# A change to a kernel

A Trainium2 kernel in raw Bass. Each change is traced through the code before it is run; then its result is given, and at the end why.

## The inputs

The reference program's inputs, by name, type and shape:

~~~text
L0_attn_x: float32 [2, 1024, 128]
L0_attn_Wq: float32 [128, 128]
L0_attn_bq: float32 [128]
L0_attn_Wk: float32 [128, 1024]
L0_attn_bk: float32 [1024]
L0_attn_Wv: float32 [128, 1024]
L0_attn_bv: float32 [1024]
L0_attn_Wo: float32 [1024, 128]
L0_attn_bo: float32 [128]
L0_attn_Wc: float32 [8, 64]
L0_ffn_group_centroids: float32 [8, 128]
L0_ffn_expert_centroids: float32 [32, 128]
L0_ffn_bias: float32 [32]
L0_ffn_wg: float32 [32, 128, 256]
L0_ffn_wu: float32 [32, 128, 256]
L0_ffn_wd: float32 [32, 256, 128]
L0_ffn_sg: float32 [128, 256]
L0_ffn_su: float32 [128, 256]
L0_ffn_sd: float32 [256, 128]
~~~

## The kernel

This version passes the check below. Parts that the changes do not touch are left out, as marked.

~~~python
from contextlib import ExitStack
import concourse.bass as bass
from concourse import mybir
F32 = mybir.dt.float32
F32R = mybir.dt.float32r
BF16 = mybir.dt.bfloat16
U32 = mybir.dt.uint32
I32 = mybir.dt.int32
ALU = mybir.AluOpType
ACT = mybir.ActivationFunctionType
AX = mybir.AxisListType
P = 128
B, T, D = 2, 1024, 128
NT = B * T // P
HT = T // P
E, G, K = 32, 8, 4
EG = E // G
KG = G // 2
HID = 256
HC = HID // P
CAP = int(B * T / E * K * 1.25)
PAIR = 2 * CAP
PT = PAIR // P
NPAIR = E // 2
SLOTS = E * CAP
SKIP = 2 * SLOTS
DX = D + 8
X_TOK, X_EXP = D, D + 1
RES = K * B * T
LAYER = 2 * RES
OUTSTANDING = 1
NH, LAT, HD = 16, 64, 8
HG = 4
NG = NH // HG
RW = 32
R0 = 2
VW = LAT + 1
SCALE = 1.0 / 8.0
NEG = -1.0e30
C_ID, C_TRI, C_CS, C_ONE, C_I8, C_I32 = 0, 128, 256, 384, 512, 520
C_SQ, C_LQ, C_SK, C_LK, C_S2, C_L2, C_EPS = 552, 553, 554, 555, 556, 557, 558
C_TOK, C_EID, C_K, C_N = 560, 576, 581, 585
ROWS = [(i, c, min(512, (i + 1) * P) if c == 0 else (i - 3) * P) for i in range(HT) for c in range(1 + i // 4)]
NS = 2 * len(ROWS)
CHUNKS = [(j, j * P, 512 - j * P, 0) for j in range(4)] + \
         [(j, max(512, j * P), 1024 - max(512, j * P), 1) for j in range(8)]
NC = len(CHUNKS)
SLOT = HG * NC
LAG = 3
DIAG = [n for n, (j, t0, w, _) in enumerate(CHUNKS) if t0 == j * P]
AT_QK, AT_SPLIT, AT_COMB, AT_TR, AT_CNT, AT_SLOTS, AT_S0 = 0, 2, 3, 11, 7, 9, 18
AT_MAX, AT_MT, AT_QC = AT_S0 + NS, AT_S0 + NS + 2, AT_S0 + NS + 3
G_COMB, G_LN1, G_ROUTE = 0, 1, NG
G_SCAT = (NG + 1, NG + 2)
LAST = [(0, 1), (1, 3), (3, 6), (6, 8)]
LAST_PE = 6
ROUTES = [(0, 0, HT // 2), (0, HT // 2, HT), (1, 0, HT), (0, 0, HT), (1, 0, HT // 2), (1, HT // 2, HT)]
L1 = 3
def score_bank(f):
    return {1: 4, 3: 2, 5: 4}.get(f, 6)
def program(nc, x, Wq, bq, WkT, bk, Wv, bv, Wo, bo, WcT, gcen, ecen, ebias, wg, wu, wd, sg, su, sd, consts, out):
    xbuf = nc.dram_tensor("xbuf", [SLOTS, DX], F32).ap()
    ybuf = nc.dram_tensor("ybuf", [RES, D], F32).ap()
    x_t = x.rearrange("b (n p) d -> p (b n) d", p=P)
    out_t = out.rearrange("b (n p) d -> p (b n) d", p=P)
    with ExitStack() as ctx:
        def sb(name, shape, dt=F32):
            return ctx.enter_context(nc.sbuf_tensor(name, shape, dt))
        def sem(name):
            return ctx.enter_context(nc.semaphore(name))
        PS = ctx.enter_context(nc.psum_tensor("PS", [P, 8, 512], F32))
        def flat(b0, n):
            return PS[:, b0:b0 + n, :].rearrange("p b n -> p (b n)")
        cst = sb("cst", [P, C_N])
        identb = sb("identb", [P, P], BF16)
        trib = sb("trib", [P, P], BF16)
        onesb = sb("onesb", [P, P], BF16)
        causS = sb("causS", [P, P], BF16)
        xs = sb("xs", [P, NT, D])
        xn = sb("xn", [P, NT, DX])
        xnT = sb("xnT", [P, NT * P])
        cen = sb("cen", [G + E, D])
        cenn = sb("cenn", [G + E, D])
        cenT = sb("cenT", [P, G + E])
        csq = sb("csq", [G + E, 4])
        ebb = sb("ebb", [P, E])
        st = sb("st", [P, HT, 6])
        mv = sb("mv", [P, HT, 2])
        std = sb("std", [P, HT])
        rstd = sb("rstd", [P, HT])
        dev = sb("dev", [P, HT])
        table = sb("table", [1, 16])
        rn = sb("rn", [P, HT])
        gs = sb("gs", [P, HT, G])
        es = sb("es", [P, HT, E])
        v8 = sb("v8", [P, HT, 8])
        i8 = sb("i8", [P, HT, 8], U32)
        idf = sb("idf", [P, HT, K])
        eif = sb("eif", [P, HT, K])
        gm = sb("gm", [P, HT, G])
        pen = sb("pen", [P, HT, G])
        mk = sb("mk", [P, HT, E])
        sel = sb("sel", [P, NT, E], BF16)
        gd = sb("gd", [P, 2, HT, K])
        ge = sb("ge", [P, 2, HT, K])
        gsum = sb("gsum", [P, HT])
        pos = sb("pos", [P, HT * K])
        over = sb("over", [P, HT * K])
        keep = sb("keep", [P, HT * K])
        slf = sb("slf", [P, HT * K])
        gate = sb("gate", [P, 2, HT * K])
        sidx = sb("sidx", [P, 2, HT * K], I32)
        eid = sb("eid", [P, PT])
        hit = sb("hit", [P, PT, K])
        kth = sb("kth", [P, PT])
# ... lines 116 to 122 left out
        wo_in = sb("wo_in", [P, 8, D])
        wcT = sb("wcT", [P, 2, HD])
        bk2 = sb("bk2", [P, 8, 2])
        bvc = sb("bvc", [P, 8])
        bor = sb("bor", [1, D])
        brow = sb("brow", [1, D])
        bq2 = sb("bq2", [2, NH, HD])
        wqx = sb("wqx", [P, NH, RW])
        wkx = sb("wkx", [P, NH, RW])
        bqf = sb("bqf", [2, NH, RW])
        bkf = sb("bkf", [2, NH, RW])
        bqs = sb("bqs", [2, NH * RW])
        bqx = sb("bqx", [2, NH * RW], F32R)
        bkx = sb("bkx", [2, NH * RW], F32R)
        ones2 = sb("ones2", [2, 512], F32R)
        Qn = sb("Qn", [P, T], F32R)
        Kn = sb("Kn", [P, T], F32R)
        Qc = [sb(f"Qc{i}", [P, T], F32R) for i in range(2)]
        Kz = [sb(f"Kz{i}", [P, HG, T], F32R) for i in range(2)]
        mxp = sb("mxp", [P, HT, 2, HG])
        mxm = sb("mxm", [P, HT, HG])
        M = sb("M", [P, HT, HG, RW])
        pT = sb("pT", [P, 4, 512])
        rec = sb("rec", [P, 2, 4, 1])
        area_o = sb("area_o", [P, HT * NH * LAT])
        area_v = sb("area_v", [P, HT * NH * VW + P - VW])
        def parts(area, first, *shapes):
            views, at = [], first
            for shape, pattern, sizes in shapes:
                v = area[:, at:at + shape]
                views.append(v.rearrange(pattern, **sizes) if pattern else v)
                at += shape
            assert at <= area.shape[1]
            return views
        os_ = area_o[:].rearrange("p (i n) -> p i n", i=HT)
        vs = area_v[:, 0:HT * NH * VW].rearrange("p (j h l) -> p j h l", j=HT, h=NH)
        half = ("p (c n) -> p c n", dict(c=HC))
        sil0, sil1, hb0, hb1 = parts(area_o, 0, *[(HC * 512, *half)] * 4)
        sil, hb = [sil0, sil1], [hb0, hb1]
        xeT0, xeT1 = parts(area_o, 4 * HC * 512, *[(PAIR, None, None)] * 2)
        xeT = [xeT0, xeT1]
        rows = (PAIR, "p (t d) -> p t d", dict(d=D))
        xrows = (PT * DX, "p (t d) -> p t d", dict(d=DX))
        yo0, yo1 = parts(area_o, 4 * HC * 512 + 2 * PAIR, rows, rows)
        yo = [yo0, yo1]
        yh, = parts(area_o, 0, (HT * K * D, "p (t k d) -> p t k d", dict(t=HT, k=K)))
        wkT, = parts(area_o, 0, (NH * LAT, None, None))
        wide = (2 * HID, "p (a n) -> p a n", dict(a=2))
        deep = (2 * HC * D, "p (a c n) -> p a c n", dict(a=2, c=HC))
        wgt0, wgt1, wut0, wut1, wdt0, wdt1, xe0, xe1 = parts(
            area_v, 0, wide, wide, wide, wide, deep, deep, xrows, xrows)
        wgt, wut, wdt, xe = [wgt0, wgt1], [wut0, wut1], [wdt0, wdt1], [xe0, xe1]
        oh, pc, geq = parts(yg[:].rearrange("p t k d -> p (t k d)"), 0, *[(HT * K * E, "p (n e) -> p n e", dict(e=E))] * 2,
                            (HT * KG * G, "p (n e) -> p n e", dict(e=G)))
        yT = parts(area_v, 0, (T, None, None), (T, None, None))
        s_const = sem("s_const")
        s_x = sem("s_x")
        s_cen = sem("s_cen")
        s_w = sem("s_w")
        s_zero = sem("s_zero")
        s_zero1 = sem("s_zero1")
        s_fill = sem("s_fill")
        s_filly = sem("s_filly")
        s_cst = sem("s_cst")
        s_dve = sem("s_dve")
        s_act = sem("s_act")
        s_cn = sem("s_cn")
        s_cnn = sem("s_cnn")
        s_ct = sem("s_ct")
        s_ctc = sem("s_ctc")
        s_wk = sem("s_wk")
        s_ax = sem("s_ax")
        ln_stat = sem("ln_stat")
        ln_std = sem("ln_std")
        xn_ready = sem("xn_ready")
        xnT_ps = sem("xnT_ps")
        xnT_ready = sem("xnT_ready")
        sc_ready = sem("sc_ready")
        sc_read = sem("sc_read")
        sel_ready = sem("sel_ready")
        gd_ready = sem("gd_ready")
        ge_ready = sem("ge_ready")
        cum_ready = sem("cum_ready")
        slot_ready = sem("slot_ready")
        scat = sem("scat")
        sh_gu = sem("sh_gu")
        sh_sil = sem("sh_sil")
        sh_h = sem("sh_h")
        sh_y = sem("sh_y")
        sh_x = sem("sh_x")
        w_in = [sem(f"w_in{j}") for j in range(2)]
        d_in = [sem(f"d_in{j}") for j in range(2)]
        x_in = [sem(f"x_in{j}") for j in range(2)]
        xeT_ps = sem("xeT_ps")
        xeT_sb = sem("xeT_sb")
        gu_ready = sem("gu_ready")
        sil_ready = sem("sil_ready")
        h_ready = sem("h_ready")
        y_ps = sem("y_ps")
        y_sb = sem("y_sb")
        idx_step = sem("idx_step")
        y_begun = sem("y_begun")
        y_out = [sem(f"y_out{j}") for j in range(2)]
        gath = [sem(f"gath{t}") for t in range(HT)]
        gath_h = [sem(f"gath_h{q}") for q in range(len(LAST))]
        term = sem("term")
        total = sem("total")
        last_x = sem("last_x")
        comb = sem("comb")
        v_ps = sem("v_ps")
        v_a = sem("v_a")
        v_ones = sem("v_ones")
        qk_ps = sem("qk_ps")
        tq_ready = sem("tq_ready")
        qk_split = sem("qk_split")
        kz_ready = sem("kz_ready")
        s_ready = sem("s_ready")
        smax = sem("smax")
        m_ready = sem("m_ready")
        mt_ready = sem("mt_ready")
        qc_ready = sem("qc_ready")
        st_ready = sem("st_ready")
        exp_done = sem("exp_done")
        mask_done = sem("mask_done")
        pv_done = sem("pv_done")
        norm_done = sem("norm_done")
        yt_ps = sem("yt_ps")
        yt_a = sem("yt_a")
        yt_d = sem("yt_d")
        wo_ps = sem("wo_ps")
        wo_x = sem("wo_x")
        s_out = sem("s_out")
        ident = cst[:, C_ID:C_ID + P]
        block = ctx.enter_context(nc.Block())
        N_W = 13 * 16
        @block.sync
        def _(sp):
            sp.dma_start(cst[:], consts).then_inc(s_const, 16)
            for h in range(4):
                sp.dma_start(xs[:, 4 * h:4 * h + 4, :], x_t[:, 4 * h:4 * h + 4, :]).then_inc(s_x, 16)
            sp.dma_start(cen[0:G, :], gcen).then_inc(s_cen, 16)
            sp.dma_start(cen[G:G + E, :], ecen).then_inc(s_cen, 16)
            sp.dma_start(ebb[:], ebias.partition_broadcast(P)).then_inc(s_cen, 16)
            sp.wait_ge(s_zero, 2)
            zt = Kz[0][:].rearrange("p h t -> p (h t)").bitcast(F32)
            zrow = SLOTS * DX // P // 4
            xb_flat = xbuf.rearrange("(p c) d -> p (c d)", p=P)
            for k in range(4):
                sp.dma_start(xb_flat[:, k * zrow:(k + 1) * zrow], zt[:, 0:zrow]).then_inc(s_fill, 16)
            sp.dma_start(sgw[:], sg).then_inc(s_w, 16)
            sp.dma_start(suw[:], su).then_inc(s_w, 16)
            sp.dma_start(sdw[:], sd.rearrange("(c p) d -> p c d", p=P)).then_inc(s_w, 16)
            sp.dma_start(wkT, WkT).then_inc(s_w, 16)
            sp.dma_start(wq_in[:].rearrange("p h d -> p (h d)"), Wq).then_inc(s_w, 16)
            sp.dma_start(wv_in[:], Wv).then_inc(s_w, 16)
            sp.dma_start(wo_in[:], Wo.rearrange("(c p) d -> p c d", p=P)).then_inc(s_w, 16)
            for a in range(2):
                sp.dma_start(wcT[a * LAT:(a + 1) * LAT, a, :], WcT).then_inc(s_w, 16)
            sp.dma_start(bq2[:].rearrange("a h d -> a (h d)"), bq).then_inc(s_w, 16)
            sp.dma_start(bk2[:], bk).then_inc(s_w, 16)
            sp.dma_start(bvc[:], bv).then_inc(s_w, 16)
            sp.dma_start(bor[:], bo.rearrange("(a n) -> a n", a=1)).then_inc(s_w, 16)
            yb_flat = ybuf.rearrange("(p c) d -> p (c d)", p=P)
            for k in range(2):
                sp.dma_start(yb_flat[:, k * HG * T:(k + 1) * HG * T], zt).then_inc(s_filly, 16)
            def pair_in(L, n, j):
                first = isinstance(n, int)
                if first:
                    gate_up_in(n, j)
                    down_in(n, j)
                else:
                    sp.wait_ge(h_ready, n * 4 + (4 * NPAIR * L - 2))
                sp.wait_ge(scat, 64 * 16 * (L + 1))
                sp.dma_start(xe[j], xbuf[bass.ds(n * PAIR, PAIR)].rearrange("(c p) d -> p c d", p=P)).then_inc(x_in[j], 16)
                if not first:
                    gate_up_in(n, j)
                    sp.wait_ge(y_sb, n * 2 + 2 * NPAIR * L)
                    down_in(n, j)
            def gate_up_in(n, j):
                sp.dma_start(wgt[j], wg[bass.ds(n * 2, 2)].rearrange("e p h -> p e h")).then_inc(w_in[j], 16)
                sp.dma_start(wut[j], wu[bass.ds(n * 2, 2)].rearrange("e p h -> p e h")).then_inc(w_in[j], 16)
            def down_in(n, j):
                for a in range(2):
                    sp.dma_start(wdt[j][:, a], wd[bass.ds(n * 2 + a, 1)].rearrange("e (c p) d -> p (e c) d", p=P))\
                        .then_inc(d_in[j], 16)
            def expert_pairs(L):
                for j in range(2):
                    pair_in(L, j, j)
                with sp.Fori(0, NPAIR // 2 - 1) as it:
                    for j in range(2):
                        pair_in(L, it * 2 + (j + 2), j)
            def results(L, H, t):
                if t == 0:
                    for j in range(2):
                        sp.wait_ge(y_out[j], 16 * PT * NPAIR // 2 * (L + 1))
                if 2 * L + H > 0:
                    sp.wait_ge(comb, (2 * L + H - 1) * HT + t + 1)
                tile = H * HT + t
                sp.dma_start(yg[:, t], ybuf[tile * P * K:(tile + 1) * P * K].rearrange("(p k) d -> p k d", k=K))\
                    .then_inc(gath[t], 16)
            expert_pairs(0)
            for t in range(HT):
                results(0, 0, t)
            for t in range(HT):
                results(0, 1, t)
            for Gi in range(B * NG):
                sp.wait_ge(qk_split, 2 * Gi + 2)
                sp.wait_ge(s_fill, 64)
                sp.wait_ge(s_filly, 32)
                sp.wait_ge(s_zero1, 1)
                for h in range(HG):
                    sp.dma_start(Kz[Gi % 2][RW * h:RW * h + RW, h, :].bitcast(F32),
                                 Kn[RW * h:RW * h + RW, :].bitcast(F32)).then_inc(kz_ready, 16)
            sp.wait_ge(wo_x, 2 * HT)
            expert_pairs(1)
            for q, (t0, t1) in enumerate(LAST):
                for t in range(2 * q, 2 * q + 2):
                    results(1, 0, t)
                sp.dma_start(yh[:, t0:t1], ybuf[(HT + t0) * P * K:(HT + t1) * P * K]
                             .rearrange("(t p k) d -> p t k d", k=K, p=P)).then_inc(gath_h[q], 16)
            for t in (0, 1, 2, 3, 8, 9, 10, 11, 4, 5, 6, 7, 12, 13, 14, 15):
                if HT <= t < HT + LAST_PE:
                    sp.wait_ge(last_x, t - HT + 1)
                else:
                    sp.wait_ge(comb, NT + 1 + (t if t < HT else t - LAST_PE))
                sp.dma_start(out_t[:, t, :], xs[:, t, :]).then_inc(s_out, 16)
            sp.wait_ge(s_out, 16 * NT)
        @block.gpsimd
        def _(pool):
            for k, done in enumerate((s_zero, s_zero1)):
                nc.gpsimd.memset(Kz[k][:].rearrange("p h t -> p (h t)").bitcast(F32), 0.0).then_inc(done, 1)
            def scatter(L, H, lo, hi):
                pool.wait_ge(s_fill, 16 * 4)
                for t in range(lo, hi):
                    for k in range(K):
                        sent = (2 * L + H) * HT * K + t * K + k
                        if sent >= OUTSTANDING:
                            pool.wait_ge(scat, 16 * (sent - OUTSTANDING + 1))
                        scatter_one(L, H, t, k)
            def scatter_one(L, H, t, k):
                for f, route in enumerate(ROUTES):
                    if k == 0 and (L, H, t) == (f >= L1, *route[:2]):
                        pool.wait_ge(slot_ready, f + 1)
                pool.indirect_dma_start(
                    xbuf[:, :], bass.IndirectOffsetOnAxis(ap=sidx[:, H, t * K + k:t * K + k + 1], axis=0),
                    xn[:, H * HT + t, :], None, bounds_check=SLOTS - 1, oob_is_err=False).then_inc(scat, 16)
            def heads(Gi, zero):
                for n in range(SLOT):
                    N = SLOT * Gi + n
                    if n % NC in DIAG:
                        pool.wait_ge(exp_done, N + 1)
                        block_ = pT[:, N % 4, 0:P]
                        nc.gpsimd.affine_select(out=block_, in_=block_, pattern=[[1, P]], compare_op=ALU.is_ge, fill=zero,
                                                base=0, channel_multiplier=-1).then_inc(mask_done, 1)
                    elif Gi in G_SCAT:
                        tk = (Gi - G_SCAT[0]) * HG * (NC - len(DIAG)) + n // NC * (NC - len(DIAG)) + n % NC - DIAG[3] - 1
                        scatter_one(1, 0, tk // K, tk % K)
            def results(L):
                pool.wait_ge(s_filly, 32)
                if L:
                    pool.wait_ge(comb, NT)
                with pool.Fori(0, NPAIR // 2) as it:
                    for j in range(2):
                        for a, tiles in enumerate(((0, 1), (2, 3, 4))):
                            pool.wait_ge(y_sb, it * 4 + (2 * NPAIR * L + 2 * j + a + 3))
                            pool.sem_inc(y_begun, 1)
                            for t in tiles:
                                pool.indirect_dma_start(
                                    ybuf[:, :], bass.IndirectOffsetOnAxis(ap=yidx[:, j, t:t + 1], axis=0),
                                    yo[j][:, t, :], None, bounds_check=RES - 1, oob_is_err=False).then_inc(y_out[j], 16)
            scatter(0, 0, 0, HT)
            scatter(0, 1, 0, HT)
            results(0)
            zero = pool.to_reg(0.0)
            for Gi in range(B * NG):
                heads(Gi, zero)
            scatter(1, 1, 0, HT)
            results(1)
        @block.scalar
        def _(act):
            act.wait_ge(s_const, 16)
            act.wait_ge(s_cen, 48)
            nc.scalar.activation(cenn[:], cen[:], ACT.Square, accum_out=csq[:, 0:1]).then_inc(s_act, 1)
            act.wait_ge(s_act, 1)
            nc.scalar.activation(csq[:, 1:2], csq[:, 0:1], ACT.Sqrt).then_inc(s_cn, 1)
            n_tables = [0]
            def load_table(function):
                nc.scalar.activation(table[:, n_tables[0]:n_tables[0] + 1], cst[0:1, C_ONE:C_ONE + 1], function)
                n_tables[0] += 1
            def ln_std_dev(r):
                load_table(ACT.Sqrt)
                act.wait_ge(ln_stat, r + 1)
                nc.scalar.activation(std[:], mv[:, :, 1], ACT.Sqrt, bias=cst[:, C_EPS:C_EPS + 1])
                nc.scalar.activation(dev[:], mv[:, :, 1], ACT.Sqrt, scale=float(D)).then_inc(ln_std, 1)
            def ln_scaled(r, H):
                for q in range(2):
                    act.wait_ge(xnT_ps, 2 * r + q + 1)
                    nc.scalar.activation(xnT[:, H * T + 512 * q:H * T + 512 * q + 512], PS[:, q, :], ACT.Copy)\
                        .then_inc(xnT_ready, 1)
            def gates(f):
                H, a, b = ROUTES[f]
                load_table(ACT.Exp)
                act.wait_ge(gd_ready, f + 1)
                nc.scalar.activation(ge[:, H, a:b], gd[:, H, a:b], ACT.Exp).then_inc(ge_ready, 1)
            def shared(L):
                load_table(ACT.Silu)
                for q in range(4):
                    for c in range(HC):
                        n = 8 * L + 2 * q + c
                        act.wait_ge(sh_gu, n + 1)
                        if n >= 4:
                            act.wait_ge(sh_h, n - 3)
                        nc.scalar.activation(sil[q % 2][:, c, :], PS[:, 2 + c, :], ACT.Silu).then_inc(sh_sil, 1)
            def experts(L):
                turned(L, 0, 0)
                with act.Fori(0, NPAIR // 2 - 1) as it:
                    for j in range(2):
                        pair(L, it, j)
                for j in range(2):
                    pair(L, NPAIR // 2 - 1, j)
            def turned(L, it, j):
                act.wait_ge(xeT_ps, it * 2 + (NPAIR * L + j + 1))
                nc.scalar.activation(xeT[j][:], flat(0, 2)[:, 0:PAIR], ACT.Copy).then_inc(xeT_sb, 1)
            def pair(L, it, j):
                for a in range(2):
                    for c in range(HC):
                        act.wait_ge(gu_ready, it * 8 + (4 * NPAIR * L + 4 * j + 2 * a + c + 1))
                        act.wait_ge(h_ready, it * 8 + (4 * NPAIR * L + 4 * j + 2 * a + c + 1))
                        nc.scalar.activation(sil[a][:, c, 0:CAP], PS[:, 2 + c, 0:CAP], ACT.Silu).then_inc(sil_ready, 1)
                if not (isinstance(it, int) and j):
                    turned(L, it + j, 1 - j)
            def q_round(Gi):
                act.wait_ge(qk_ps, 2 * Gi + 1)
                if Gi:
                    act.wait_ge(qc_ready, Gi)
                nc.scalar.activation(Qn[:], flat(0, 2), ACT.Identity, scale=cst[:, C_SQ:C_SQ + 1]).then_inc(tq_ready, 1)
            def k_round(Gi):
                act.wait_ge(qk_ps, 2 * Gi + 2)
                if Gi:
                    act.wait_ge(kz_ready, 16 * HG * Gi)
                nc.scalar.activation(Kn[:], flat(2, 2), ACT.Identity, scale=cst[:, C_SK:C_SK + 1]).then_inc(tq_ready, 1)
            def values(b):
                if b:
                    act.wait_ge(wo_ps, HT)
                for j in range(HT):
                    if b and j == 2:
                        ln_std_dev(4)
                    if b and j == 4:
                        ln_scaled(4, 0)
                    act.wait_ge(v_ps, HT * b + j + 1)
                    nc.scalar.activation(vs[:, j, :, 0:LAT], flat(4 + 2 * (j % 2), 2).rearrange("p (h l) -> p h l", l=LAT),
                                         ACT.Copy).then_inc(v_a, 1)
            def heads(Gi):
                if Gi == G_LN1:
                    ln_std_dev(3)
                for n in range(SLOT):
                    N = SLOT * Gi + n
                    if n == AT_QK + 1 and Gi + 1 < B * NG:
                        q_round(Gi + 1)
                    if n == AT_QK + 2 and Gi + 1 < B * NG:
                        k_round(Gi + 1)
                    if n == AT_TR + 1 and Gi == G_LN1:
                        ln_scaled(3, 1)
                    if n == AT_CNT and Gi == G_ROUTE:
                        gates(L1)
                    w = CHUNKS[n % NC][2]
                    act.wait_ge(st_ready, N + 1)
                    if N >= 4:
                        act.wait_ge(pv_done, N - 3)
                    nc.scalar.activation(pT[:, N % 4, 0:w], PS[:, 4 + N % 2, 0:w], ACT.Exp).then_inc(exp_done, 1)
            def out_rows(b):
                for i in range(HT):
                    n = HT * b + i
                    act.wait_ge(yt_ps, n + 1)
                    if n >= 2:
                        act.wait_ge(wo_ps, n - 1)
                    nc.scalar.activation(yT[i % 2][:, 0:512], PS[:, 2 * (i % 2), :], ACT.Copy).then_inc(yt_a, 1)
# ... lines 500 to 516 left out
                out_rows(b)
            ln_std_dev(5)
            ln_scaled(5, 1)
            for f in (4, 5):
                gates(f)
            shared(1)
            experts(1)
            for t in range(LAST_PE + 1):
                if t < LAST_PE:
                    if t in dict(LAST):
                        act.wait_ge(gath_h[[t0 for t0, t1 in LAST].index(t)], 16)
                    for k in range(K):
                        ins = nc.scalar.activation(yh[:, t, k, :], yh[:, t, k, :], ACT.Copy,
                                                   scale=gate[:, 1, t * K + k:t * K + k + 1])
                    ins.then_inc(term, 1)
                if t:
                    act.wait_ge(total, t)
                    nc.scalar.activation(xs[:, HT + t - 1, :], PS[:, (t - 1) % 4, 0:D], ACT.Copy).then_inc(last_x, 1)
        @block.vector
        def _(dve):
            n_dve = [0]
            def link(ins):
                n_dve[0] += 1
                ins.then_inc(s_dve, 1)
                dve.wait_ge(s_dve, n_dve[0])
            tt, ts, stt = nc.vector.tensor_tensor, nc.vector.tensor_scalar, nc.vector.scalar_tensor_tensor
            nc.vector.memset(wcT[:], 0.0).then_inc(s_zero, 1)
            nc.vector.memset(M[:], 0.0)
            nc.vector.memset(mxp[:], -3.0e38)
            nc.vector.memset(wqx[:], 0.0)
            nc.vector.memset(wkx[:], 0.0)
            nc.vector.memset(bqf[:], 0.0)
            link(nc.vector.memset(bkf[:], 0.0))
            nc.vector.memset(bkf[:, :, 0:R0], 1.0)
            nc.vector.memset(ones2[:].bitcast(F32), 1.0)
            nc.vector.memset(xn[:, :, D:DX], 0.0)
            nc.vector.memset(st[:], 0.0)
            nc.vector.memset(mv[:], 0.0).then_inc(h_ready, 2)
            nc.vector.memset(rn[:], 0.0).then_inc(y_sb, 2)
            nc.vector.memset(rec[:], 0.0).then_inc(y_ps, 2)
            nc.vector.memset(gsum[:], 0.0)
            nc.vector.memset(mxm[:], 0.0)
            dve.wait_ge(s_const, 16)
            nc.vector.tensor_copy(identb[:], ident)
            nc.vector.tensor_copy(trib[:], cst[:, C_TRI:C_TRI + P])
            nc.vector.tensor_copy(onesb[:], cst[:, C_ONE:C_ONE + P])
            link(nc.vector.tensor_copy(causS[:], cst[:, C_CS:C_CS + P]))
            nc.vector.memset(rstd[:], 0.0).then_inc(s_cst, 1)
            dve.wait_ge(s_cn, 1)
            link(ts(csq[:, 2:3], csq[:, 1:2], 1e-12, None, ALU.max))
            link(nc.vector.reciprocal(csq[:, 3:4], csq[:, 2:3]))
            ts(cenn[:], cen[:], csq[:, 3:4], None, ALU.mult).then_inc(s_cnn, 1)
            dve.wait_ge(s_ct, 1)
            nc.vector.tensor_copy(cenT[:], PS[:, 6, 0:G + E]).then_inc(s_ctc, 1)
            def fold():
                dve.wait_ge(s_w, N_W)
                dve.wait_ge(s_wk, 1)
                for r in range(3):
                    c = slice(R0 + HD * r, R0 + HD * r + HD)
                    ts(wqx[:, :, c], wq_in[:], SCALE, None, ALU.mult)
                    ts(bqf[:, :, c], bq2[:], SCALE, None, ALU.mult)
                    nc.vector.tensor_copy(wkx[:, :, c], PS[:, 6, 0:P].rearrange("p (h d) -> p h d", d=HD))
                    link(nc.vector.tensor_copy(bkf[:, :, c], PS[0:2, 7, 0:P].rearrange("p (h d) -> p h d", d=HD)))
                nc.vector.tensor_copy(brow[:], PS[0:1, 7, P:2 * P])
                for src, dst in ((bqf, bqx), (bkf, bkx)):
                    f = src[:].rearrange("p h r -> p (h r)")
                    link(ts(bqs[:].bitcast(F32R), f, cst[0:2, C_S2:C_S2 + 1], None, ALU.mult))
                    link(stt(dst[:], f, cst[0:2, C_L2:C_L2 + 1], bqs[:], ALU.mult, ALU.add))
                nc.vector.memset(rstd[:], 0.0).then_inc(s_ax, 1)
            def ln(r, H):
                t0 = H * HT
                if r != 5:
                    for t in range(HT):
                        ins = nc.vector.bn_stats(st[:, t, :], xs[:, t0 + t, :])
                    link(ins)
                for t in range(HT):
                    ins = nc.vector.bn_aggr(mv[:, t, :], st[:, t, :])
                ins.then_inc(ln_stat, 1)
                dve.wait_ge(ln_std, r + 1)
                link(nc.vector.reciprocal(rstd[:], std[:]))
                link(tt(rn[:], dev[:], rstd[:], ALU.mult))
                link(ts(rn[:], rn[:], 1e-12, None, ALU.max))
                nc.vector.reciprocal(rn[:], rn[:])
                if r >= 2:
                    dve.wait_ge(scat, 64 * 16)
                for t in range(HT):
                    ts(xn[:, t0 + t, 0:D], xs[:, t0 + t, :], mv[:, t, 0:1], rstd[:, t:t + 1], ALU.subtract, ALU.mult)\
                        .then_inc(xn_ready, 1)
            def route_scores(f):
                H, a, b = ROUTES[f]
                n = b - a
                bank = score_bank(f)
                dve.wait_ge(sc_ready, f + 1)
                sc = PS[:, bank, a * (G + E):b * (G + E)].rearrange("p (t n) -> p t n", n=G + E)
                link(tt(gs[:, a:b], sc[:, :, 0:G], rn[:, a:b].unsqueeze(2).broadcast_to([P, n, G]), ALU.mult))
                tt(es[:, a:b], sc[:, :, G:G + E], rn[:, a:b].unsqueeze(2).broadcast_to([P, n, E]), ALU.mult).then_inc(sc_read, 1)
            def route_groups(f):
                H, a, b = ROUTES[f]
                n = b - a
                dve.wait_ge(sc_read, f + 1)
                link(tt(es[:, a:b], es[:, a:b], ebb[:].unsqueeze(1).broadcast_to([P, n, E]), ALU.add))
                for t in range(a, b):
                    ins = nc.vector.max(v8[:, t, :], gs[:, t, :])
                link(ins)
                for t in range(a, b):
                    ins = nc.vector.max_index(i8[:, t, :], v8[:, t, :], gs[:, t, :])
                link(ins)
                link(nc.vector.tensor_copy(idf[:, a:b], i8[:, a:b, 0:KG]))
                link(tt(geq[:, a * KG:b * KG], cst[:, C_I8:C_I8 + G].unsqueeze(1).broadcast_to([P, n * KG, G]),
                        idf[:, a:b].rearrange("p t k -> p (t k)").unsqueeze(2).broadcast_to([P, n * KG, G]), ALU.is_equal))
                link(nc.vector.tensor_reduce(gm[:, a:b], geq[:, a * KG:b * KG].rearrange("p (t k) g -> p t g k", k=KG), AX.X, ALU.add))
                ts(pen[:, a:b], gm[:, a:b], 1.0e9, -1.0e9, ALU.mult, ALU.add)
                gmf = gm[:, a:b].rearrange("p t g -> p (t g)").unsqueeze(2).broadcast_to([P, n * G, EG])
                pnf = pen[:, a:b].rearrange("p t g -> p (t g)").unsqueeze(2).broadcast_to([P, n * G, EG])
                mkf = mk[:, a:b].rearrange("p t (g e) -> p (t g) e", e=EG)
                link(tt(mkf, es[:, a:b].rearrange("p t (g e) -> p (t g) e", e=EG), gmf, ALU.mult))
                link(tt(mkf, mkf, pnf, ALU.add))
            def route_experts(f):
                H, a, b = ROUTES[f]
                n = b - a
                for t in range(a, b):
                    ins = nc.vector.max(v8[:, t, :], mk[:, t, :])
                link(ins)
                tt(gd[:, H, a:b], v8[:, a:b, 0:K], v8[:, a:b, 0:1].broadcast_to([P, n, K]), ALU.subtract).then_inc(gd_ready, 1)
                for t in range(a, b):
                    ins = nc.vector.max_index(i8[:, t, :], v8[:, t, :], mk[:, t, :])
                link(ins)
                link(nc.vector.tensor_copy(eif[:, a:b], i8[:, a:b, 0:K]))
            def route_hot(f):
                H, a, b = ROUTES[f]
                n = b - a
                link(tt(oh[:, a * K:b * K], cst[:, C_I32:C_I32 + E].unsqueeze(1).broadcast_to([P, n * K, E]),
                        eif[:, a:b].rearrange("p t k -> p (t k)").unsqueeze(2).broadcast_to([P, n * K, E]), ALU.is_equal))
                with nc.allow_low_precision("zeros and ones"):
                    nc.vector.tensor_reduce(sel[:, H * HT + a:H * HT + b, :], oh[:, a * K:b * K].rearrange("p (t k) e -> p t e k", k=K),
                                            AX.X, ALU.add).then_inc(sel_ready, 1)
            def route_slots(f):
                H, a, b = ROUTES[f]
                n = b - a
                dve.wait_ge(ge_ready, f + 1)
                link(nc.vector.tensor_reduce(gsum[:, a:b], ge[:, H, a:b], AX.X, ALU.add))
                link(nc.vector.reciprocal(gsum[:, a:b], gsum[:, a:b]))
                tt(ge[:, H, a:b], ge[:, H, a:b], gsum[:, a:b].unsqueeze(2).broadcast_to([P, n, K]), ALU.mult)
                dve.wait_ge(cum_ready, f + 1)
                cnt = PS[:, score_bank(f) + 1, (H * HT + a) * E:(H * HT + b) * E].rearrange("p (t e) -> p t e", e=E)
                link(tt(pc[:, a * K:b * K].rearrange("p (t k) e -> p t k e", k=K), oh[:, a * K:b * K].rearrange("p (t k) e -> p t k e", k=K),
                        cnt.unsqueeze(2).broadcast_to([P, n, K, E]), ALU.mult))
                link(nc.vector.tensor_reduce(pos[:, a * K:b * K], pc[:, a * K:b * K], AX.X, ALU.add))
                ts(over[:, a * K:b * K], pos[:, a * K:b * K], float(CAP), float(SKIP), ALU.is_gt, ALU.mult)
                ts(keep[:, a * K:b * K], pos[:, a * K:b * K], float(CAP), 0.5, ALU.is_le, ALU.mult)
                link(stt(slf[:, a * K:b * K], eif[:, a:b].rearrange("p t k -> p (t k)"), float(CAP), pos[:, a * K:b * K], ALU.mult, ALU.add))
                nc.vector.tensor_copy(xn[:, H * HT + a:H * HT + b, X_EXP:X_EXP + K], eif[:, a:b])
                ts(xn[:, H * HT + a:H * HT + b, X_TOK], cst[:, C_TOK + H * HT + a:C_TOK + H * HT + b],
                   float(LAYER if f >= L1 else 0), None, ALU.add)
                link(tt(gate[:, H, a * K:b * K], ge[:, H, a:b].rearrange("p t k -> p (t k)"), keep[:, a * K:b * K], ALU.mult))
                stt(sidx[:, H, a * K:b * K], slf[:, a * K:b * K], -1.0, over[:, a * K:b * K], ALU.add, ALU.add).then_inc(slot_ready, 1)
            def shared(L):
                for q in range(4):
                    for c in range(HC):
                        n = 8 * L + 2 * q + c
                        dve.wait_ge(sh_sil, n + 1)
                        if n >= 4:
                            dve.wait_ge(sh_y, (n - 4) // 2 + 1)
                        tt(hb[q % 2][:, c, :], sil[q % 2][:, c, :], PS[:, 4 + c, :], ALU.mult).then_inc(sh_h, 1)
                    if q:
                        shared_x(L, q - 1)
                shared_x(L, 3)
            def shared_x(L, q):
                dve.wait_ge(sh_y, 4 * L + q + 1)
                xq = xs[:, 4 * q:4 * q + 4, :].rearrange("p t d -> p (t d)")
                stt(xq, PS[:, 6 + q % 2, :], 0.5, xq, ALU.mult, ALU.add).then_inc(sh_x, 1)
            def result_rows(L, it, j):
                def step(i):
                    return it * 8 + (4 * NPAIR * L + 4 * j + i)
                dve.wait_ge(x_in[j], it * 16 + (16 * NPAIR // 2 * L + 16))
                tt(hit[:], xe[j][:, :, X_EXP:X_EXP + K], eid[:].unsqueeze(2).broadcast_to([P, PT, K]), ALU.is_equal)\
                    .then_inc(idx_step, 1)
                dve.wait_ge(idx_step, step(1))
                ts(eid[:], eid[:], 2.0, None, ALU.add)
                tt(hit[:], hit[:], cst[:, C_K:C_K + K].unsqueeze(1).broadcast_to([P, PT, K]), ALU.mult).then_inc(idx_step, 1)
                dve.wait_ge(idx_step, step(2))
# ... lines 698 to 704 left out
            def experts(L):
                link(nc.vector.tensor_copy(eid[:], cst[:, C_EID:C_EID + PT]))
                two_pairs(L, 0)
                with dve.Fori(0, NPAIR // 2 - 1) as it:
                    two_pairs(L, it + 1)
# ... lines 710 to 728 left out
            def combine(L, H):
                for t0 in range(0, HT, 4):
                    combine_tiles(H, yg, range(t0, t0 + 4), lambda t: dve.wait_ge(gath[t], 16 * (2 * L + H + 1)))
                dve.wait_ge(comb, HT * (2 * L + H + 1))
# ... lines 733 to 747 left out
            def qk_parts(Gi):
                for q, (dst, col) in enumerate(((Qn, C_LQ), (Kn, C_LK))):
                    dve.wait_ge(tq_ready, 2 * Gi + q + 1)
                    stt(dst[:], flat(2 * q, 2), cst[:, col:col + 1], dst[:].bitcast(F32), ALU.mult, ALU.add)\
                        .then_inc(qk_split, 1)
            def row_max(Gi, s):
                i, c, w = ROWS[s // 2]
                hp = s % 2
                dve.wait_ge(s_ready, NS * Gi + s + 1)
                nc.vector.tensor_reduce(mxp[:, i, c, 2 * hp:2 * hp + 2], PS[:, 2 * hp:2 * hp + 2, 0:w], AX.X, ALU.max)\
                    .then_inc(smax, 1)
            def max_parts(Gi):
                dve.wait_ge(smax, NS * Gi + NS)
                link(tt(mxm[:], mxp[:, :, 0, :], mxp[:, :, 1, :], ALU.max))
                if Gi:
                    dve.wait_ge(mt_ready, Gi)
                link(ts(M[:, :, :, 0].bitcast(F32R), mxm[:], -1.0, None, ALU.mult))
                stt(M[:, :, :, 1].bitcast(F32R), mxm[:], -1.0, M[:, :, :, 0], ALU.mult, ALU.subtract)\
                    .then_inc(m_ready, 1)
            def q_with_max(Gi):
                dve.wait_ge(mt_ready, Gi + 1)
                tt(Qc[Gi % 2][:], flat(0, 2), Qn[:].bitcast(F32), ALU.add).then_inc(qc_ready, 1)
            def normalise(Gi, hh, half):
                X = HG * Gi + hh
                dve.wait_ge(pv_done, SLOT * Gi + NC * hh + (4 if half == 0 else NC))
                o = PS[:, 6 + half, :].rearrange("p (t l) -> p t l", l=P)
                link(nc.vector.reciprocal(rec[:, half], o[:, :, LAT:VW]))
                h = (Gi % NG) * HG + hh
                tt(os_[:, 4 * half:4 * half + 4, h * LAT:(h + 1) * LAT], o[:, :, 0:LAT],
                   rec[:, half].broadcast_to([P, 4, LAT]), ALU.mult).then_inc(norm_done, 1)
            def value_ones(b):
                if b:
                    dve.wait_ge(wo_ps, HT)
                nc.vector.memset(area_v[:, HT * NH * VW:], 0.0)
                nc.vector.memset(vs[:, :, :, LAT:VW], 1.0).then_inc(v_ones, 1)
            def heads(Gi):
                if Gi == G_LN1:
                    ln(3, 1)
                for n in range(SLOT):
                    if n % NC == 7:
                        normalise(Gi, n // NC, 0)
                    if n % NC == 3 and n > NC:
                        normalise(Gi, n // NC - 1, 1)
                    if Gi + 1 < B * NG:
                        if n == AT_SPLIT:
                            qk_parts(Gi + 1)
                        if AT_S0 <= n < AT_MAX:
                            row_max(Gi + 1, n - AT_S0)
                        if n == AT_MAX:
                            max_parts(Gi + 1)
                        if n == AT_QC:
                            q_with_max(Gi + 1)
                    if n == AT_COMB and Gi == G_COMB:
                        combine(0, 1)
                    if n == AT_SLOTS and Gi == G_ROUTE:
                        route_slots(L1)
                normalise(Gi, HG - 1, 1)
# ... lines 805 to 820 left out
            def stats(i):
                dve.wait_ge(wo_x, HT + i + 1)
                return nc.vector.bn_stats(st[:, i, :], xs[:, HT + i, :])
            def add_x(b, i):
                dve.wait_ge(wo_ps, HT * b + i + 1)
                xt = xs[:, HT * b + i, :]
                tt(xt, PS[:, 6 + i % 2, 0:D], xt, ALU.add).then_inc(wo_x, 1)
# ... lines 828 to 863 left out
        def _(pe):
            mm = nc.tensor.matmul
            def ln(r, H):
                for q in range(2):
                    for t in range(4):
                        tile = 4 * q + t
                        pe.wait_ge(xn_ready, HT * r + tile + 1)
                        ins = nc.tensor.transpose(PS[:, q, t * P:(t + 1) * P], xn[:, H * HT + tile, 0:D], ident)
                    ins.then_inc(xnT_ps, 1)
            def scores(f, r):
                H, a, b = ROUTES[f]
                pe.wait_ge(xnT_ready, 2 * r + (1 if b < HT else 2))
                for t in range(a, b):
                    c0 = (H * HT + t) * P
                    ins = mm(PS[:, score_bank(f), t * (G + E):(t + 1) * (G + E)], xnT[:, c0:c0 + P], cenT[:], start=True, stop=True)
                ins.then_inc(sc_ready, 1)
            def counts(f):
                H, t0, t1 = ROUTES[f]
                t0, t1 = H * HT + t0, H * HT + t1
                def cols(a, b):
                    return PS[:, score_bank(f) + 1, a * E:b * E]
                for j in range(t1 - 1):
                    if j == t0:
                        pe.wait_ge(sel_ready, f + 1)
                    a = max(j + 1, t0)
                    mm(cols(a, t1).rearrange("p (t e) -> p t e", e=E), onesb[:],
                       sel[:, j:j + 1, :].broadcast_to([P, t1 - a, E]), start=(j == 0), stop=False, skip_group_check=True)
                mm(cols(t0, t1), trib[:], sel[:, t0:t1, :].rearrange("p t e -> p (t e)"), start=False, stop=True,
                   skip_group_check=True).then_inc(cum_ready, 1)
            def shared(L):
                def down(q):
                    pe.wait_ge(sh_h, 8 * L + 2 * q + 2)
                    if q >= 2:
                        pe.wait_ge(sh_x, 4 * L + q - 1)
                    for c in range(HC):
                        for t in range(4):
                            ins = mm(PS[:, 6 + q % 2, t * D:(t + 1) * D], hb[q % 2][:, c, t * P:(t + 1) * P], sdw[:, c, :],
                                     start=(c == 0 and t == 0), stop=(c == HC - 1), skip_group_check=True)
                    ins.then_inc(sh_y, 1)
# ... lines 903 to 913 left out
            def experts(L):
                pe.wait_ge(sh_x, 4 * L + 4)
                turn(L, 0, 0)
                with pe.Fori(0, NPAIR // 2 - 1) as it:
                    for j in range(2):
                        pair(L, it, j)
                for j in range(2):
                    pair(L, NPAIR // 2 - 1, j)
            def turn(L, it, j):
                pe.wait_ge(x_in[j], it * 16 + (16 * NPAIR // 2 * L + 16))
                for t in range(PT):
                    ins = nc.tensor.transpose(flat(0, 2)[:, t * P:(t + 1) * P], xe[j][:, t, 0:D], ident)
                ins.then_inc(xeT_ps, 1)
            def pair(L, it, j):
                pe.wait_ge(w_in[j], it * 32 + (32 * NPAIR // 2 * L + 32))
                pe.wait_ge(xeT_sb, it * 2 + (NPAIR * L + j + 1))
                for a in range(2):
                    gate_up(L, it, j, a)
                pe.wait_ge(d_in[j], it * 32 + (32 * NPAIR // 2 * L + 32))
                down(L, it, j, 0)
                if not (isinstance(it, int) and j):
                    turn(L, it + j, 1 - j)
                down(L, it, j, 1)
            def gate_up(L, it, j, a):
                rhs = xeT[j][:, a * CAP:(a + 1) * CAP]
                for c in range(HC):
                    pe.wait_ge(h_ready, it * 8 + (4 * NPAIR * L + 4 * j + 2 * a + c + 1))
                    mm(PS[:, 2 + c, 0:CAP], wgt[j][:, a, c * P:(c + 1) * P], rhs, start=True, stop=True)
                    mm(PS[:, 4 + c, 0:CAP], wut[j][:, a, c * P:(c + 1) * P], rhs, start=True, stop=True)\
                        .then_inc(gu_ready, 1)
            def down(L, it, j, a):
                pe.wait_ge(y_sb, it * 4 + (2 * NPAIR * L + 2 * j + a + 1))
                tiles = ((0, P, 0, 0), (P, P, 0, 1), (2 * P, 64, 0, 2)) if a == 0 else \
                    ((64, P, 0, 1), (64 + P, P, 0, 2), (0, 64, 64, 0))
                for c in range(HC):
                    pe.wait_ge(h_ready, it * 8 + (4 * NPAIR * L + 4 * j + 2 * a + c + 3))
                    for n, (col, m, p0, t) in enumerate(tiles):
                        ins = mm(PS[p0:p0 + m, 6 + a, t * D:(t + 1) * D], hb[a][:, c, col:col + m], wdt[j][:, a, c, :],
                                 start=(c == 0 and n == 0) , stop=(c == HC - 1), skip_group_check=True)
                ins.then_inc(y_ps, 1)
            def value_half(b, j, c):
                if j >= 2 and c == 0:
                    pe.wait_ge(v_a, HT * b + j - 1)
                ins = mm(PS[:, 4 + 2 * (j % 2) + c, :], xnT[:, (HT * b + j) * P:(HT * b + j + 1) * P],
                         wv_in[:, 512 * c:512 * c + 512], start=True, stop=True)
                if c:
                    ins.then_inc(v_ps, 1)
            def value_tile(b, j):
                value_half(b, j, 0)
                value_half(b, j, 1)
            def qk(Gi):
# ... lines 965 to 973 left out
                for q, (w, bias) in enumerate(((wqx, bqx), (wkx, bkx))):
                    for c in range(2):
                        o = PS[:, 2 * q + c, :]
                        mm(o, w[:].rearrange("p h r -> p (h r)")[:, gc], xnT[:, b * T + 512 * c:b * T + 512 * c + 512],
                           start=True, stop=False)
                        ins = mm(o, bias[:, gc], ones2[:], start=False, stop=True)
                    ins.then_inc(qk_ps, 1)
            def s_rows(Gi, s):
# ... lines 982 to 996 left out
                for hh in range(2 if diag else 0):
                    ins = mm(PS[:, 2 * hp + hh, w - P:w], identb[:], causS[:], start=False, stop=True)
                ins.then_inc(s_ready, 1)
            def max_rows(Gi):
                pe.wait_ge(m_ready, Gi + 1)
                for i in range(HT):
                    ins = nc.tensor.transpose(flat(0, 2)[:, i * P:(i + 1) * P], M[:, i].rearrange("p h r -> p (h r)"), ident)
                ins.then_inc(mt_ready, 1)
            def s_cols(Gi, n):
                N = SLOT * Gi + n
                j, t0, w, _ = CHUNKS[n % NC]
                if N >= 2:
                    pe.wait_ge(exp_done, N - 1)
                mm(PS[:, 4 + N % 2, 0:w], Kz[Gi % 2][:, n // NC, j * P:(j + 1) * P], Qc[Gi % 2][:, t0:t0 + w],
                   start=True, stop=True).then_inc(st_ready, 1)
            def pv(Gi, n):
                N = SLOT * Gi + n
                j, t0, w, half = CHUNKS[n % NC]
                X = HG * Gi + n // NC
# ... lines 1016 to 1029 left out
            def heads(Gi):
                pe.wait_ge(qc_ready, Gi + 1)
                for n in range(SLOT):
                    s_cols(Gi, n)
                    if n >= LAG:
                        pv(Gi, n - LAG)
                    if Gi + 1 < B * NG:
                        if n == AT_QK:
                            qk(Gi + 1)
                        if AT_S0 <= n < AT_MAX:
                            s_rows(Gi + 1, n - AT_S0)
                        if n == AT_MT:
                            max_rows(Gi + 1)
                    if n == AT_TR and Gi == G_LN1:
                        pe.wait_ge(qk_split, 2 * Gi + 4)
                        ln(3, 1)
                    if n == AT_CNT and Gi == G_ROUTE:
                        pe.wait_ge(qk_split, 2 * Gi + 4)
                        counts(L1)
                for n in range(SLOT - LAG, SLOT):
                    pv(Gi, n)
# ... lines 1051 to 1064 left out
            def out_proj(b, i):
                n = HT * b + i
                pe.wait_ge(yt_a, n + 1)
                pe.wait_ge(yt_d, n + 1)
                if i >= 2:
                    pe.wait_ge(wo_x, n - 1)
                o = PS[:, 6 + i % 2, 0:D]
                mm(o, cst[0:1, C_ONE:C_ONE + P], brow[:], start=True, stop=False)
                for c in range(8):
                    ins = mm(o, yT[i % 2][:, c * P:(c + 1) * P], wo_in[:, c, :], start=False, stop=(c == 7))
                ins.then_inc(wo_ps, 1)
            pe.wait_ge(s_const, 16)
# ... lines 1077 to 1094 left out
            for c in range(8):
                mm(PS[:, 6, c * 2 * HD:(c + 1) * 2 * HD], wkT[:, c * P:(c + 1) * P], wc2, start=True, stop=True)
                mm(PS[0:2, 7, c * 2 * HD:(c + 1) * 2 * HD], bk2[:, c, :], wc2, start=True, stop=True)
            mm(PS[0:1, 7, P:2 * P], cst[0:1, C_ONE:C_ONE + 1], bor[:], start=True, stop=False)
            for c in range(8):
                ins = mm(PS[0:1, 7, P:2 * P], bvc[:, c:c + 1], wo_in[:, c, :], start=False, stop=(c == 7))
            ins.then_inc(s_wk, 1)
            pe.wait_ge(s_ax, 1)
# ... lines 1103 to 1137 left out
            for t in range(LAST_PE):
                o = PS[:, t % 4, 0:D]
                if t >= 4:
                    pe.wait_ge(last_x, t - 3)
                mm(o, ident, xs[:, HT + t, :], start=True, stop=False)
                pe.wait_ge(term, t + 1)
                for k in range(K):
                    ins = mm(o, ident, yh[:, t, k, :], start=False, stop=(k == K - 1))
                ins.then_inc(total, 1)
_INS = ['L0_attn_x', 'L0_attn_Wq', 'L0_attn_bq', 'L0_attn_Wk', 'L0_attn_bk', 'L0_attn_Wv', 'L0_attn_bv', 'L0_attn_Wo',
        'L0_attn_bo', 'L0_attn_Wc', 'L0_ffn_group_centroids', 'L0_ffn_expert_centroids', 'L0_ffn_bias', 'L0_ffn_wg',
        'L0_ffn_wu', 'L0_ffn_wd', 'L0_ffn_sg', 'L0_ffn_su', 'L0_ffn_sd']
def shape_constants():
    import numpy as np
    c = np.zeros((P, C_N), np.float32)
    p, q = np.arange(P)[:, None], np.arange(P)[None, :]
    c[:, C_ID:C_ID + P] = p == q
    c[:, C_TRI:C_TRI + P] = p <= q
# ... lines 1156 to 1169 left out
    c[:, C_ONE:C_ONE + P] = 1.0
    return c
def layouts(inputs):
    import numpy as np
    a = {n: np.asarray(inputs[n]) for n in _INS[1:10]}
    pairs = NH * LAT // P
    return {
        'L0_attn_bq': np.stack([a['L0_attn_bq']] * 2),
        'L0_attn_Wk': a['L0_attn_Wk'].T.reshape(pairs, P, D).transpose(1, 0, 2).reshape(P, -1),
        'L0_attn_bk': np.stack([a['L0_attn_bk'].reshape(pairs, P).T] * 2, axis=2),
        'L0_attn_bv': a['L0_attn_bv'].reshape(pairs, P).T,
        'L0_attn_Wc': a['L0_attn_Wc'].T,
    }
def kernel(**inputs):
# ... lines 1184 to 1186 left out
    from concourse.bass_utils import run_bass_kernel_spmd as _run
    nc = _bacc.Bacc("TRN2", target_bir_lowering=False, num_devices=1)
    arrays, args = {}, []
    laid = layouts(inputs)
    for name in _INS:
        a = _np.ascontiguousarray(laid.get(name, inputs[name]))
        arrays[f"in_{name}_dram"] = a
        args.append(nc.dram_tensor(f"in_{name}_dram", a.shape, _mybir.dt.from_np(a.dtype), kind="ExternalInput").ap())
    arrays["in_consts_dram"] = shape_constants()
    args.append(nc.dram_tensor("in_consts_dram", (P, C_N), _mybir.dt.float32, kind="ExternalInput").ap())
    args.append(nc.dram_tensor("out_0_dram", (B, T, D), _mybir.dt.float32, kind="ExternalOutput").ap())
    program(nc, *args)
    r = _run(nc, [arrays], core_ids=[0])
    return r.results[0]["out_0_dram"]
~~~

## The check

Each version is built for the chip and then run in the instruction-level simulator with its race detector on. The run must end, and the outputs must be finite and agree with the reference within bounds. A version can fail by a data race, a semaphore race, a deadlock, NaN or inf, wrong values, a read of memory that it has not written, or a refusal by the build. The simulator fills memory that was never written with NaN and refuses most reads of bytes that still belong to an earlier tile. The race detector takes semaphore waits and drains, with what follows from them, as order. Queue order serves between TensorE's matmuls and transposes, except in the row-tile case below; on another engine it does not order a compute instruction's write after an earlier compute instruction's read, whatever the distance. It also counts as data races, when nothing orders them, two engines on one PSUM bank and 32-partition quadrant, reads included; two matmuls from different row tiles of one tiling mode into one bank and quadrant; and two Pool instructions in which different Q7 cores both read or both write the same 16 partitions, the cores being counted from each operand's start partition. A wait on an engine's compute instruction covers its earlier compute instructions. Most reads of SBUF or PSUM bytes last written under another tensor's name are refused, padding included.

## Change 1, to the kernel above

~~~diff
--- before.py
+++ after.py
@@ -28,7 +28,7 @@
 X_TOK, X_EXP = D, D + 1
 RES = K * B * T
 LAYER = 2 * RES
-OUTSTANDING = 1
+OUTSTANDING = 2
 NH, LAT, HD = 16, 64, 8
 HG = 4
 NG = NH // HG
~~~

### Trace

1. The diff has one hunk: `OUTSTANDING = 1` becomes `OUTSTANDING = 2`. The name is read only in `scatter` on the Pool queue. It sets the threshold and first use of `pool.wait_ge(scat, 16 * (sent - OUTSTANDING + 1))`. The buffers behind it are `xbuf` (written), `xn` and `sidx` (read). No shape, tile, bank or index changes.

2. Old values, `scatter(0, 0, 0, HT)`: `sent` is `(2 * L + H) * HT * K + t * K + k`. At sent 0 there is no wait. At sent 1 the wait is `scat >= 16`, with one DMA issued. At sent 31 it is 496, with 31 issued. Each wait equals 16 times the number of DMAs issued so far, so every increment issued must have arrived and no subset can serve.

3. New values: sent 0 and sent 1 go out with no wait between them. At sent 2 the wait is `scat >= 16`, with two DMAs issued and up to 32 increments due. At sent 3 it is 32, with three issued. At sent 31 it is 480, with 31 issued. At sent 63, the last of `scatter(0, 1, 0, HT)`, it is 992 of a possible 1008. Each threshold is one DMA short of the total in flight.

4. Can different increments meet the wait at sent 2? Both DMAs carry `.then_inc(scat, 16)` on the same semaphore. The Trainium skill's DMA page says 16 engines finish independently and each posts its own +1, and that with two DMAs in flight on one semaphore the earlier threshold can be met before the earlier DMA has landed. Scatter 1's increments can therefore make up all or part of 16. The only candidates for closing this are an ordering between scatters 0 and 1. Both come from Pool, but the same page states that DMAs through one queue are not ordered at completion. In `scatter_one`, the other wait is `slot_ready` at `k == 0`, which orders DVE against Pool, not DMA against DMA. Nothing closes it.

5. Does anything downstream use the partial count as data order? `sp.wait_ge(scat, 64 * 16 * (L + 1))` needs 1024 for L=0, which is all 64 issued. In `ln`, `dve.wait_ge(scat, 64 * 16)` guards the rewrite of `xn` and also needs all 64. Those consumers keep full counts, so their bytes are safe.

6. Is there a new data race in `xbuf`? Scatters 0 and 1 write rows chosen by `sidx`. Each kept token-expert choice gets its own slot from `slf`, and overflow is sent beyond `SLOTS - 1` through `SKIP`. In group heads, `scatter_one(1, 0, tk // K, tk % K)` already sends DMAs with no `scat` wait among them, so overlapping scatters of that kind add no new sort of access. The zero fill is still covered by `pool.wait_ge(s_fill, 16 * 4)`.

7. Do those ungated scatters weaken the finding? There are 2 groups of HG * (12 - 8) = 16, so 32 DMAs, tk 0 to 31. After them comes `scatter(1, 1, 0, HT)` with sent = 96. The old wait was 16 * 96 = 1536, all of the 32+32+32 issued, and hence unambiguous despite the burst. The new wait is 16 * 95 = 1520 with 96 issued: different sets of 1520 of the 1536 increments can meet it. This is a second place with the same fault. At sent 127 the value is 2016 of 2032.

8. Other shared DMA semaphores, for comparison: `s_cen` is waited at 48 for three loads, `s_w` at `N_W` = 208 for thirteen, `kz_ready` on Act at 16 * HG * Gi, and `w_in[j]` at 32 for two loads, with the next use of that j gated by `h_ready`. All are full totals, so none meets a threshold with a subset.

9. Deadlock: every threshold falls by 16 and all increments still come, so no wait becomes unreachable. `scat` ends at 2048 for 128 DMAs, which the L=1 wait needs. Values and memory use do not move either, so NaN, wrong values and a build refusal have no source here.

10. Weighing: the ambiguous wait at sent 2 is structural, present on every schedule, and the first place met. The count 16 can be supplied by scatter 0 or scatter 1. The later data consumers are guarded by full counts, so a data race is the less likely label. The forecast is a semaphore race on `scat`. The remaining doubt is whether the detector takes same-queue Pool DMAs as ordered in their increments.

Verdict before the run: it fails with a semaphore race (chance of passing: 9 in 100).

### Result

The version failed with a semaphore race.

~~~text
SemaphoreRace: Pool (I-416) waits for semaphore $129 scat >= 16, which can be met by Pool (I-410) (incremented it to 16) and also by Pool (I-413) (incremented it to 32): on hardware the wait may pass after either.
~~~

## Trying a fix

Step 4, with step 7 for sent 96, found this. I-416 is the sent-2 scatter's wait, `scat >= 16`; I-410 and I-413 are scatters 0 and 1. Each outstanding scatter needs its own semaphore, with full-count waits on both in `scatter`, `pair_in` and `ln`.

~~~diff
--- before.py
+++ after.py
@@ -205,5 +205,5 @@
         cum_ready = sem("cum_ready")
         slot_ready = sem("slot_ready")
-        scat = sem("scat")
+        scat = [sem(f"scat{j}") for j in range(OUTSTANDING)]
         sh_gu = sem("sh_gu")
         sh_sil = sem("sh_sil")
@@ -293,5 +293,6 @@
                 else:
                     sp.wait_ge(h_ready, n * 4 + (4 * NPAIR * L - 2))
-                sp.wait_ge(scat, 64 * 16 * (L + 1))
+                for landed in scat:
+                    sp.wait_ge(landed, 64 * 16 // OUTSTANDING * (L + 1))
                 sp.dma_start(xe[j], xbuf[bass.ds(n * PAIR, PAIR)].rearrange("(c p) d -> p c d", p=P)).then_inc(x_in[j], 16)
                 if not first:
@@ -358,5 +359,5 @@
                         sent = (2 * L + H) * HT * K + t * K + k
                         if sent >= OUTSTANDING:
-                            pool.wait_ge(scat, 16 * (sent - OUTSTANDING + 1))
+                            pool.wait_ge(scat[k % OUTSTANDING], 16 * (sent // OUTSTANDING))
                         scatter_one(L, H, t, k)
             def scatter_one(L, H, t, k):
@@ -366,5 +367,5 @@
                 pool.indirect_dma_start(
                     xbuf[:, :], bass.IndirectOffsetOnAxis(ap=sidx[:, H, t * K + k:t * K + k + 1], axis=0),
-                    xn[:, H * HT + t, :], None, bounds_check=SLOTS - 1, oob_is_err=False).then_inc(scat, 16)
+                    xn[:, H * HT + t, :], None, bounds_check=SLOTS - 1, oob_is_err=False).then_inc(scat[k % OUTSTANDING], 16)
             def heads(Gi, zero):
                 for n in range(SLOT):
@@ -599,5 +600,6 @@
                 nc.vector.reciprocal(rn[:], rn[:])
                 if r >= 2:
-                    dve.wait_ge(scat, 64 * 16)
+                    for landed in scat:
+                        dve.wait_ge(landed, 64 * 16 // OUTSTANDING)
                 for t in range(HT):
                     ts(xn[:, t0 + t, 0:D], xs[:, t0 + t, :], mv[:, t, 0:1], rstd[:, t:t + 1], ALU.subtract, ALU.mult)\
~~~

K is 4, so the parity of k is that of sent. At sent 2 the even semaphore has one DMA issued and waits for 16; at sent 96 it has 48 issued and waits for 768. Consumers wait for 512 on both, and for 1024 in layer 1. Scatters stay two deep. The risks are one more semaphore and a left-out use of `scat`; the trace names no further use, so both weigh little. Chance of passing: 90 in 100.

The patched version passed the check.

The run confirms that one semaphore per parity removes the race, without added order; it was not run on a chip. "Each outstanding scatter needs its own semaphore" is too broad: the ungated scatters in `heads` put 16 DMAs on each, safely: the waits in `scatter` and `pair_in` take full totals. "And for 1024 in layer 1" holds for `pair_in` alone. `ln` waits for 512 on both in every round from 2 on, and the layer 1 scatters issued before `ln(5, 1)` are ordered after the increments that it counts, through DVE's earlier `ln` waits and `slot_ready`. "Scatters stay two deep" holds for `scatter` alone, and after the burst in `heads` only from sent 97 on, since the wait at sent 96 covers `scat[0]` alone. Nothing of the change is given up, but `k % OUTSTANDING` works only while `OUTSTANDING` divides `K`.

## Why change 1 failed

A threshold identifies its DMAs only if no increment outside those it counts can help to reach it. The Trainium skill's DMA page gives the reason: a DMA's engines finish independently, and two DMAs in flight on one semaphore can fill an earlier threshold. At `OUTSTANDING = 1` the threshold equalled all increments issued, which protected the same lines.

On a chip the early pass is real, but in the printed code this wait only throttles issue. The readers of `xbuf` and the rewrite of `xn` wait for full counts, so no wrong data follows from the printed lines (not run).

The trace in hindsight. The forecast was right, and step 4 decided it. Step 7's second place follows by the same arithmetic, but the message does not report it; the patched version removes it too, with 768 due and 768 issued on `scat[0]`. The doubt left in step 10, whether queue order on Pool would count as ordering the increments, is settled: the checker does not take it so.

To carry over. When a change lets more than one DMA be in flight on a semaphore, compare each wait's threshold with all increments issued by then. If it is smaller, and a later DMA was issued before the ones that the threshold counts were known complete, different DMAs can meet it. Give the DMAs that a wait must tell apart separate semaphores, and let each wait take the full total issued on its own, or see that each increment it does not count is ordered after the wait or after the increments it counts.
